# A change to a kernel

A Trainium2 kernel in raw Bass. Each change is traced through the code before it is run; then its result is given, and at the end why.

## The inputs

From the reference program:

~~~python
kernel_name = 'mk_gnn_resnorm_d1_gnn_r8_4d5555'
~~~

The reference program's inputs, by name, type and shape:

~~~text
x: float32 [12500, 128]
src: int32 [200000]
dst: int32 [200000]
edge_type_9: int32 [200000]
L0_gnn_W_msg: float32 [128, 128]
L0_gnn_b_msg: float32 [128]
L0_gnn_edge_embed: float32 [9, 128]
L0_gnn_W_ih: float32 [384, 128]
L0_gnn_W_hh: float32 [384, 128]
L0_gnn_b_ih: float32 [384]
L0_gnn_b_hh: float32 [384]
~~~

## The kernel

This version passes the check below. Parts that the changes do not touch are left out, as marked.

~~~python
import math
import concourse.bass as bass
from concourse import mybir
from contextlib import ExitStack
N, H, E, NT = 12500, 128, 200000, 9
P = 128
G = 4
TILES = 1564
ND = 3072
BN = 256
FB = 128
RUN = 16
NQ = ND // FB
CB0 = ND // BN
MOST = 4
HI = 98
HC = NT + HI
TAIL = N - (HI - 1) * P
SPREAD = math.sqrt(E * math.sqrt(ND / N) * (1 - math.sqrt(ND / N)))
T0 = int((E * math.sqrt(ND / N) - 4.5 * SPREAD) // (G * P)) * G
TC = int((E * math.sqrt(ND / N) + 4.5 * SPREAD) // P) + 2
NG = TILES - T0
GROUPS = NG // G
EP = TILES * P
W = 96
NB = 3
RING = 17
OB = 4
KB = 3 * OB
ROUNDS = TILES // RING
GP = 256
R = 4 * BN
NBLK = (N + BN - 1) // BN
ACC = N + 100
DUMP = N
EPS = 1e-5
MARGIN = 100.0
PARTS = 49
XU = 4
UNITS = -(-HI // XU)
PRE = 9
PER = 2
LEAD = 4
REST = 4
AHEAD = 3
SWITCH = 22
FIRST = 8
STEPS = (3, 4)
SHIFT = 3
XS = 3 * HI * H // 2
BW = HC * FB // 2
# ... lines 52 to 56 left out
ALU = mybir.AluOpType
ACT = mybir.ActivationFunctionType
AX = mybir.AxisListType.X
ET = mybir.EngineType
def place(rank):
    return N * (rank / E) ** 2
def width(g):
    r = min(E, T0 * P + 512 * (g + 1))
    nodes = 512 * 2.0 * N * r / (E * E)
    return min(W, 4 * math.ceil((nodes + 7.0 * math.sqrt(512.0) * nodes / 512 + 4) / 4))
def tiles_for(n, m):
    mean = E * (math.sqrt((n + m) / N) - math.sqrt(n / N))
    return math.ceil((mean + 5.5 * math.sqrt(mean) + 1) / P)
def windows_of(run):
    out, n = [], run * RUN
    while n < (run + 1) * RUN:
        m = max([1] + [k for k in range(2, MOST + 1) if n % RUN + k <= RUN and tiles_for(n, k) == 1])
        out.append((n, m, tiles_for(n, m)))
        n += m
    return out
def even_blocks():
    work = {r: sum(t for _, _, t in windows_of(r)) for r in range(ND // RUN)}
    blocks = [[] for _ in range(NQ)]
    for r in sorted(work, key=lambda r: -work[r]):
        room = [b for b in blocks if len(b) < FB // RUN]
        min(room, key=lambda b: sum(work[k] for k in b)).append(r)
    blocks.sort(key=lambda b: sum(work[k] for k in b))
    return [r for b in blocks[:1] + blocks[:0:-1] for r in b]
RUNS = even_blocks()
NODES = [r * RUN + k for r in RUNS for k in range(RUN)]
PLACE = {n: i for i, n in enumerate(NODES)}
DS = [(n, m, k, tiles) for r in RUNS for n, m, tiles in windows_of(r) for k in range(tiles)]
SLOTS_N = len(DS)
J = -(-SLOTS_N // P)
BANKS = ND // MOST
def pieces(e):
    n, m, _, _ = DS[e]
    out, d = [], 0
    while d < m:
        b, held = divmod(PLACE[n] + d, MOST)
        w = min(m - d, MOST - held)
        out.append((b, held, d, w))
        d += w
    return out
BANK_LAST = {b: e for e in range(SLOTS_N) for b, _, _, _ in pieces(e)}
def slot_table():
    thr = [float(n) for n, _, _, _ in DS] + [0.0] * (J * P - SLOTS_N)
    off = [float(P * k) for _, _, k, _ in DS] + [0.0] * (J * P - SLOTS_N)
    end = [float(n + m) if k == t - 1 else -1.0 for n, m, k, t in DS] + [-1.0] * (J * P - SLOTS_N)
    return [[t[j * P + p] for t in (thr, off, end) for j in range(J)] for p in range(P)]
STAGES = ("hh", "ms", "ih", "rz", "t2", "th", "yt", "turn", "bn", "sd", "ln")
SLOTS = (("hh", "ms"), ("ih", "rz"), (), ("t2", "th", "zero"), ("yt",), (), ("turn",), ("bn", "sd"), ("ln",))
# ... lines 109 to 128 left out
    def pick(g, top):
        if first and added >= 2 * (first[0] + 1):
            return first.pop(0)
        if main and (g >= GROUPS or top - MARGIN >= BN * (main[0] + 1)):
            return main.pop(0)
        return None
# ... lines 135 to 168 left out
        for _ in range(PER):
# ... lines 170 to 197 left out
TN = 3 * -(-J // 4)
ITEMS, LB, UB, LATE = schedule()
WG = [width(g) for g in range(GROUPS)]
ORDER = [it[2] for it in ITEMS if it[0] == "hh"]
POS = {b: i for i, b in enumerate(ORDER)}
STORES = [BN // RUN if b < CB0 else 1 for b in ORDER]
def stored(i):
    return 16 * sum(STORES[i % 2:i + 1:2])
def updates_before():
    n, start, out = 0, 0, {}
    for it in ITEMS:
        if it[0] in ("G", "end"):
            start = n
        if it[0] == "hh":
            out[("sums", it[1])] = start
        out[it] = n
        if it[0] == "wrap":
            start = n + 2
        n += {"GA": 1, "zero": 1, "wrap": 2}.get(it[0], 0)
    return out
BEFORE = updates_before()
def wing(i, slow):
    return 0 if slow or i < LATE else (i - LATE + 1) % 2
def before(i, slow):
    j = i - 1
    while j >= 0 and wing(j, slow) != wing(i, slow):
        j -= 1
    return j + 1
def gnn_kernel(nc, x, xT, srcT, dstT, typT, dstG, dstC, dstS, dstB, rec, srcA, typA, dstE, low, table,
               wmT, bmsg, emb, wihT, whhT, bih, bhh, out):
    ctx = ExitStack()
    with ctx:
        def sb(name, shape, dt=F32):
            return ctx.enter_context(nc.sbuf_tensor(name, shape, dt))
        def pb(name, shape):
            return ctx.enter_context(nc.psum_tensor(name, shape, F32))
        def sem(name):
            return ctx.enter_context(nc.semaphore(name))
        mem = sb("mem", [P, XS + 2 * (R + W) + 2 * BW])
        xs = mem[:, 0:XS].bitcast(BF16).rearrange("p (h c f) -> p h c f", c=3, h=HI)
        ring = mem[:, XS:XS + 2 * (R + W)].rearrange("p (a n) -> p a n", a=2)
        bw = [mem[:, XS + 2 * (R + W) + k * BW:XS + 2 * (R + W) + (k + 1) * BW] for k in range(2)]
        Bb = [b.bitcast(F16).rearrange("p (h d) -> p h d", h=HC) for b in bw]
# ... lines 241 to 246 left out
        def early(n):
            at[0] += n
            assert at[0] <= BW
            return bw[0][:, at[0] - n:at[0]]
# ... lines 251 to 280 left out
        ident = sb("ident", [P, P])
        nid = sb("nid", [P, P], BF16)
# ... lines 283 to 290 left out
        ohl = sb("ohl", [P, KB, P], BF16)
        sel = sb("sel", [P, NT, NT], BF16)
        tohs = sb("tohs", [P, NT])
        spare = sb("spare", [P, 1])
        mm = sb("mm", [P, 2, 2])
        den = sb("den", [P, 2, BN])
        wm = sb("wm", [P, H])
        em = sb("em", [NT, H])
        bmb = sb("bmb", [NT, H])
        wih = sb("wih", [P, 3 * H])
        whh = sb("whh", [P, 3 * H])
        bi = sb("bi", [P, 3])
        bh = sb("bh", [P, 3])
        bs = sb("bs", [P, 2])
        eps = sb("eps", [P, 1])
        xb = sb("xb", [P, 2, BN])
        arena = sb("arena", [P, 8 * BN])
        x1 = arena[:, :].rearrange("p (c n) -> p c n", c=4)
        temps = [arena[:, 0:6 * BN], mem[:, 0:6 * BN]]
        rzs = [a[:, 0:2 * BN].rearrange("p (a n) -> p a n", a=2) for a in temps]
        tns = [a[:, 2 * BN:5 * BN].rearrange("p (a n) -> p a n", a=3) for a in temps]
        yTs = [a[:, 5 * BN:6 * BN] for a in temps]
        yo = arena[:, 6 * BN:8 * BN].rearrange("p (a s h) -> p a s h", a=2, s=2)
        st = sb("st", [P, 2, 6])
        mv = sb("mv", [P, 2, 2])
        rs = sb("rs", [P, 2])
        sd = sb("sd", [P, 2])
        x_d = nc.dram_tensor("x_split", (N, 3 * H), BF16, kind="Internal").ap()
        g_d = nc.dram_tensor("g_scratch", (2 * GP,), F32, kind="Internal").ap()
        psb = pb("psb", [P, NB, 512])
        psf = pb("psf", [P, 512])
        psg = pb("psg", [P, 512])
        pA = pb("pA", [P, 512])
        pB = pb("pB", [P, 512])
        pC = pb("pC", [P, 512])
        xbank = [pA[:, :], pB[:, :], pC[:, :], psf[:, :]]
        banks = [(pA[:, :], pB[:, :], pC[:, :]), (psb[:, 0, :], psb[:, 1, :], psb[:, 2, :])]
        g2 = psg[:, 0:2 * W].rearrange("p (a w) -> p a w", a=2)
        g2s = psg[:, 0:2 * P].rearrange("p (a w) -> p a w", a=2)
        names = ("s_idx s_gl s_dt s_tl s_lb s_w s_io s_id s_d s_mg s_sg s_bg s_fl s_tab s_dc s_so "
                 "s_blk s_fine s_ptr s_rec s_bad s_sum s_prm s_tm s_te s_cp s_si s_st "
                 "s_used s_oh s_grp s_acc s_ok s_kd s_eb s_fd s_toh s_tr s_sl s_main "
                 "s_pm s_ms s_hh s_pg s_rz s_t2 s_n s_y s_pt s_mv s_sd s_ln s_xc s_p1 s_xe s_p2 s_xl s_xw s_nid").split()
        S = {n: sem(n) for n in names}
        s_g = [sem(f"s_g{i}") for i in range(RING)]
        s_xd = [sem(f"s_xd{i}") for i in range(4)]
        s_x = [sem(f"s_x{i}") for i in range(2)]
        s_o = [sem(f"s_o{i}") for i in range(2)]
        def xg32(slot):
            return xg[:, slot, 0:2 * H].bitcast(F32)
        def onehots(g):
            w = WG[g]
            f = ohs[:, g % AHEAD, 0:G * w]
            halves = f.bitcast(BF16).rearrange("p (g w k) -> p g w k", g=G, k=2)
            return f.rearrange("p (g w) -> p g w", g=G), halves[:, :, :, 1]
        def unit(u):
            return u * XU, min((u + 1) * XU, HI)
        def size(b):
            n = min(BN, N - b * BN)
            return b * BN, n, n // 2
        def read_flag(engine):
            return nc.values_load(flag[0:1, 0:1], engines=[engine], min_val=0, max_val=100,
                                  skip_runtime_bounds_check_because="a count of violated conditions")
        def store(sp, i):
            n0, n, q = size(ORDER[i])
            sp.wait_ge(S["s_ln"], i + 1)
            if ORDER[i] < CB0:
                for k in range(BN // RUN):
                    n, p = NODES[n0 + k * RUN], k * RUN // 2
                    sp.dma_start(out[n:n + RUN, :].rearrange("(p s) h -> p (s h)", s=2),
                                 yo[p:p + RUN // 2, i % 2, :, :].rearrange("p s h -> p (s h)")).then_inc(s_o[i % 2], 16)
            else:
                sp.dma_start(out[n0:n0 + n, :].rearrange("(p s) h -> p (s h)", s=2),
                             yo[0:q, i % 2, :, :].rearrange("p s h -> p (s h)")).then_inc(s_o[i % 2], 16)
        block = ctx.enter_context(nc.Block())
        @block.sync
        def _(sp):
# ... lines 368 to 373 left out
            def load_x(u):
                if u >= 4:
                    sp.wait_ge(S["s_p1"], u - 3)
                h0, h1 = unit(u)
                full = min(h1, HI - 1)
                sp.dma_start(x1[:, u % 4, 0:(full - h0) * H].rearrange("p (h f) -> p h f", f=H),
                             x[h0 * P:full * P, :].rearrange("(h p) f -> p h f", p=P)).then_inc(s_xd[u % 4], 16)
                if full < h1:
                    sp.dma_start(x1[0:TAIL, u % 4, (full - h0) * H:(h1 - h0) * H],
                                 x[full * P:N, :]).then_inc(s_xd[u % 4], 16)
# ... lines 384 to 393 left out
            def split_out(u):
                h0, h1 = unit(u)
                full = min(h1, HI - 1)
                sp.wait_ge(S["s_xl"], u + 1)
                sp.dma_start(x_d[h0 * P:full * P, :].rearrange("(h p) f -> p h f", p=P),
                             xs[:, h0:full, :, :].rearrange("p h c f -> p h (c f)")).then_inc(S["s_xw"], 16)
                if full < h1:
                    sp.dma_start(x_d[full * P:N, :],
                                 xs[0:TAIL, full, :, :].rearrange("p c f -> p (c f)")).then_inc(S["s_xw"], 16)
            with sp.If(bad == 0):
                for u in range(UNITS + 5):
# ... lines 405 to 408 left out
            for i, b in enumerate(ORDER):
                n0, n, q = size(b)
                if i >= 2:
                    sp.wait_ge(S["s_y"], i - 1)
                sp.dma_start(xb[:, i % 2, 0:n], xT[:, n0:n0 + n]).then_inc(s_x[i % 2], 16)
                if i >= 2:
                    store(sp, i - 2)
# ... lines 416 to 420 left out
        def _(pool):
            pool.iota(iota[:, :], [[1, MOST * HC]], base=0, channel_multiplier=0,
                      allow_small_or_imprecise_dtypes=True).then_inc(S["s_io"], 1)
            pool.iota(iotaF[:, :], [[1, W]], base=0, channel_multiplier=0,
                      allow_small_or_imprecise_dtypes=True).then_inc(S["s_io"], 1)
            pool.memset(ident[:, :], 0.0).then_inc(S["s_id"], 1)
            pool.wait_ge(S["s_id"], 1)
            pool.affine_select(out=ident[:, :], in_=ident[:, :], compare_op=ALU.not_equal, fill=1.0,
                               base=0, pattern=[[-1, P]], channel_multiplier=1).then_inc(S["s_id"], 1)
            pool.wait_ge(S["s_idx"], 16)
            def gather(p, split, idx=idx):
                if p >= RING:
                    pool.wait_ge(S["s_used"], p - RING + 1)
                pool.indirect_dma_start(
                    out=xg[:, p % RING, :] if split else xg32(p % RING), out_offset=None, in_=x_d if split else x,
                    in_offset=bass.IndirectOffsetOnAxis(ap=idx[:, p:p + 1], axis=0),
                ).then_inc(s_g[p % RING], 16)
# ... lines 438 to 465 left out
        def _(v):
            cnt = [0]
            def link(ins):
                cnt[0] += 1
                ins.then_inc(S["s_d"], 1)
                v.wait_ge(S["s_d"], cnt[0])
            def more(ins):
                cnt[0] += 1
                ins.then_inc(S["s_d"], 1)
            def settle():
                v.wait_ge(S["s_d"], cnt[0])
            v.wait_ge(S["s_id"], 2)
            v.tensor_scalar(pid[:, :], ident[:, :], 1.0, None, ALU.mult)
            v.tensor_scalar(nid[:, :], ident[:, :], -1.0, None, ALU.mult).then_inc(S["s_nid"], 1)
            v.wait_ge(S["s_dc"], 16)
            more(v.tensor_copy(coarse, coarseI))
# ... lines 482 to 514 left out
            v.wait_ge(S["s_tl"], 16)
            more(v.tensor_scalar(typ[:, :], typI, 0.0, float(NT - 1), ALU.max, ALU.min))
            v.wait_ge(S["s_dt"], 16)
            v.wait_ge(S["s_bg"], 16)
            link(v.tensor_scalar(gm[:, 0, 0:GROUPS], gm[:, 0, 0:GROUPS], float(ND), None, ALU.max))
            more(v.tensor_tensor(rel[:, :, :], dstI.rearrange("p (g t) -> p g t", t=G),
                                 gm[:, 0, 0:GROUPS].unsqueeze(2).to_broadcast([P, GROUPS, G]), ALU.subtract))
            v.wait_ge(S["s_lb"], 16)
            g0 = gm[0:1, 0, 0:GROUPS]
            def part(t, k, n):
                return t[:, k * GROUPS:k * GROUPS + n]
            more(v.tensor_scalar(vi[:, 1:2], coarse[0:1, T0:T0 + 1], float(ND), None, ALU.is_ge))
            more(v.tensor_scalar(vi[:, 2:3], coarse[0:1, TC - 1:TC], float(ND), None, ALU.is_lt))
            more(v.tensor_tensor(part(chk, 0, GROUPS), gm[0:1, 1, 0:GROUPS], g0, ALU.subtract))
            more(v.tensor_tensor(part(chk, 1, GROUPS), part(lbF, 0, GROUPS), g0, ALU.is_gt))
            more(v.tensor_tensor(part(chk, 2, GROUPS), part(lbF, 1, GROUPS), g0, ALU.is_lt))
            settle()
            link(v.tensor_tensor(part(chk, 0, GROUPS), part(chk, 0, GROUPS), part(lbF, 2, GROUPS), ALU.is_ge))
# ... lines 533 to 535 left out
            v.wait_ge(S["s_sum"], 1)
            link(v.tensor_reduce(vi[:, 3:4], psb[0:1, 0, 0:J + 1], AX, ALU.add))
            link(v.tensor_reduce(vi[:, 4:5], vi[:, 0:4], AX, ALU.add))
            v.tensor_scalar(flag[:, :], vi[:, 4:5], 100.0, None, ALU.min).then_inc(S["s_fl"], 1)
            over = chk[:, 0:GROUPS]
            for _ in range((N - ND) // R):
                link(v.tensor_scalar(over, g0, float(ND + R), float(R), ALU.is_ge, ALU.mult))
                link(v.tensor_tensor(g0, g0, over, ALU.subtract))
            more(v.tensor_scalar(gbI[:, :], g0, float(ND), None, ALU.subtract))
            v.wait_ge(S["s_w"], 16 * 7)
            more(v.tensor_tensor(em[:, :], em[:, :], bmb[:, :], ALU.add))
            link(v.tensor_tensor(bs[:, :], bi[:, 0:2], bh[:, 0:2], ALU.add))
            link(v.tensor_scalar(bs[:, 1:2], bs[:, 1:2], -1.0, None, ALU.mult))
            v.wait_ge(S["s_io"], 2)
            v.wait_ge(S["s_fl"], 1)
            bad = read_flag(ET.DVE)
            def final(kind, i, b, slow, seen):
                n0, n, q = size(b)
                k = wing(i, slow)
                _, pB, pC = banks[k]
                r = rzs[k][:, :, 0:n]
                yT = yTs[k]
                o = (n0 - ND) % R
                t = tns[k][:, :, 0:n]
                xx = xb[:, i % 2, 0:n]
                if kind == "t2":
                    v.wait_ge(S["s_rz"], 2 * i + 2)
                    v.wait_ge(S["s_pg"], i + 1)
                    link(v.scalar_tensor_tensor(out=t[:, 0, :], in0=pB[:, 0:n], scalar=bh[:, 2:3],
                                                in1=r[:, 0, :], op0=ALU.add, op1=ALU.mult))
                    v.tensor_tensor(t[:, 1, :], t[:, 0, :], pB[:, BN:BN + n], ALU.add).then_inc(S["s_t2"], 1)
                elif kind == "yt":
                    v.wait_ge(S["s_n"], i + 1)
                    link(v.tensor_tensor(t[:, 0, :], xx, t[:, 2, :], ALU.subtract))
                    link(v.tensor_tensor(t[:, 0, :], t[:, 0, :], r[:, 1, :], ALU.mult))
                    v.wait_ge(S["s_pg"], i + 1)
                    v.scalar_tensor_tensor(out=yT[:, 0:n], in0=xx, scalar=2.0, in1=t[:, 0, :],
                                           op0=ALU.mult, op1=ALU.subtract).then_inc(S["s_y"], 1)
                elif kind == "bn":
                    v.wait_ge(S["s_pt"], i + 1)
                    for s in range(2):
                        more(v.bn_stats(st[0:q, s, :], pC[0:q, BN + s * H:BN + (s + 1) * H]))
                    for s in range(2):
                        v.wait_ge(S["s_d"], cnt[0] - 1 + s)
                        ins = v.bn_aggr(mv[0:q, s, :], st[0:q, s, :])
                    ins.then_inc(S["s_mv"], 1)
                elif kind == "ln":
                    v.wait_ge(S["s_sd"], i + 1)
                    if i >= 2:
                        v.wait_ge(s_o[i % 2], stored(i - 2))
                    link(v.reciprocal(rs[0:q, :], sd[0:q, :]))
                    for s in range(2):
                        ins = v.tensor_scalar(yo[0:q, i % 2, s, :], pC[0:q, BN + s * H:BN + (s + 1) * H],
                                              mv[0:q, s, 0:1], rs[0:q, s:s + 1], ALU.subtract, ALU.mult)
                    ins.then_inc(S["s_ln"], 1)
                    v.wait_ge(S["s_ln"], i + 1)
                elif kind == "zero":
                    v.wait_ge(S["s_pm"], i + 1)
                    v.wait_ge(S["s_acc"], seen)
                    v.memset(ring[:, :, o:o + n], 0.0).then_inc(S["s_acc"], 1)
            linked = cnt[0]
            with v.If(bad == 0):
                settle()
                regs = {}
                def prepare(it):
                    if it[0] == "G":
# ... lines 602 to 605 left out
                        v.tensor_tensor(onehots(g)[0], rel[:, g, :].unsqueeze(2).to_broadcast([P, G, w]),
                                        iotaF[:, 0:w].unsqueeze(1).to_broadcast([P, G, w]), ALU.is_equal)
                        v.tensor_tensor(tohb[:, b, :, 0:NT],
                                        typ[:, g * G:g * G + G].unsqueeze(2).to_broadcast([P, G, NT]),
                                        iotaF[:, 0:NT].unsqueeze(1).to_broadcast([P, G, NT]),
                                        ALU.is_equal).then_inc(S["s_oh"], 1)
                    elif it[0] == "B":
                        a = it[1]
                        group = range(a, min(a + OB, SLOTS_N))
# ... lines 615 to 618 left out
                        for e in group:
                            w = DS[e][1] * HC
                            ins = v.tensor_scalar(ohk[:, e % KB, 0:w], iota[:, 0:w], key[:, e:e + 1], None, ALU.is_equal)
                        more(ins)
                        for e in group:
                            v.tensor_scalar(ohl[:, e % KB, :], iota[:, 0:P], lo[:, e:e + 1], None, ALU.is_equal)
# ... lines 625 to 627 left out
                        v.tensor_tensor(kinds[:, :, :, 0:NT],
                                        dtyp[:, a:a + k].unsqueeze(2).unsqueeze(3).to_broadcast([P, k, m, NT]),
                                        iota[:, 0:m * NT].rearrange("p (d t) -> p d t", t=NT).unsqueeze(1)
                                        .to_broadcast([P, k, m, NT]), ALU.is_equal).then_inc(S["s_ok"], 1)
                def dense_keys():
                    srcs, dsts, typs = (recI[:, :, :, c] for c in range(3))
# ... lines 634 to 646 left out
                def load_bases(table, at, k, hi):
                    _, vals = nc.values_load_multi_w_load_instructions(
                        table[0:1, at:at + k], engines=[ET.DVE], min_val=0, max_val=hi,
                        skip_runtime_bounds_check_because="the least destination of a group is a node")
                    return vals
# ... lines 652 to 686 left out
            with v.Else():
# ... lines 688 to 691 left out
                v.wait_ge(S["s_xe"], PRE - 1)
                v.wait_ge(S["s_xl"], PRE - 2)
                link(v.memset(mem[:, 0:2 * ACC], 0.0))
                v.wait_ge(S["s_st"], 16)
                link(v.tensor_scalar(slow_typ, slow_tI, 0.0, float(NT - 1), ALU.max, ALU.min))
                v.drain().then_inc(S["s_sl"], 1)
                with v.Fori(0, ROUNDS) as i:
                    for s in range(RING):
                        t = i * RING + s
                        v.wait_ge(S["s_tr"], t + 1)
                        v.tensor_tensor(tohs[:, :], slow_typ[:, bass.ds(t, 1)].to_broadcast([P, NT]),
                                        iotaF[:, 0:NT], ALU.is_equal).then_inc(S["s_toh"], 1)
                        v.wait_ge(S["s_tr"], t + 2)
                        v.memset(spare[:, :], 0.0)
# ... lines 706 to 713 left out
                v.drain().then_inc(S["s_main"], 1)
                for i, b in enumerate(ORDER):
                    for s in STAGES:
                        final(s, i, b, True, 0)
        @block.tensor
        def _(pe):
            def split(t):
                if t < UNITS:
                    h0, h1 = unit(t)
                    m = (h1 - h0) * H
                    pe.wait_ge(s_xd[t % 4], 16 * (t // 4 + 1) + (16 if h1 == HI else 0))
                    if t >= 4:
                        pe.wait_ge(S["s_xl"], t - 3)
                    pe.matmul(xbank[t % 4][:, 0:m], ident[:, :], x1[:, t % 4, 0:m], start=True, stop=True,
                              skip_group_check=True)
                    pe.wait_ge(S["s_xc"], t + 1)
                    pe.matmul(xbank[t % 4][:, 0:m], nid[:, :], xs[:, h0:h1, 0, :], start=False,
                              stop=True, skip_group_check=True).then_inc(S["s_p1"], 1)
                if 1 <= t <= UNITS:
                    h0, h1 = unit(t - 1)
                    m = (h1 - h0) * H
                    pe.wait_ge(S["s_xe"], t)
                    pe.matmul(xbank[(t - 1) % 4][:, 0:m], nid[:, :], xs[:, h0:h1, 1, :], start=False,
                              stop=True, skip_group_check=True).then_inc(S["s_p2"], 1)
            pe.wait_ge(S["s_id"], 2)
            pe.wait_ge(S["s_nid"], 1)
            for t in range(PRE):
                split(t)
            pe.wait_ge(S["s_bad"], 1)
            pe.matmul(psb[0:1, 0, 0:J + 1], one[:, :], badc[:, :], start=True, stop=True,
                      skip_group_check=True).then_inc(S["s_sum"], 1)
            pe.wait_ge(S["s_fl"], 1)
            bad = read_flag(ET.PE)
            def final(kind, i, b, slow, seen):
                n0, n, q = size(b)
                xx = xb[:, i % 2, 0:n]
                w = wing(i, slow)
                p = before(i, slow)
                pA, pB, pC = banks[w]
                yT = yTs[w]
                if kind == "hh":
                    if slow:
                        pe.wait_ge(S["s_main"], 1)
                    elif b < CB0:
                        pe.wait_ge(S["s_cp"], 2 * b + 2)
                    else:
                        pe.wait_ge(S["s_acc"], seen)
                    o = (n0 - ND) % R
                    sums = den[:, :, 0:n] if b < CB0 else ring[:, :, o:o + n]
                    if slow:
                        sums = whole[:, :, n0:n0 + n]
                    if p:
                        pe.wait_ge(S["s_ln"], p)
                    if i == 0 and not slow:
                        pe.wait_ge(S["s_xl"], UNITS)
                    if w and p == 0:
                        pe.wait_ge(S["s_eb"], BANKS)
                    parts = [(0, n, sums)]
                    if slow and b < CB0:
                        parts = [(k, RUN, whole[:, :, NODES[n0 + k]:NODES[n0 + k] + RUN]) for k in range(0, n, RUN)]
                    for k, m, sums in parts:
                        pe.matmul(pC[:, k:k + m], wm[:, :], sums[:, 0, :], start=True, stop=False,
                                  skip_group_check=True)
                        ins = pe.matmul(pC[:, k:k + m], em[:, :], sums[0:NT, 1, :], start=False, stop=True,
                                        skip_group_check=True)
                    ins.then_inc(S["s_pm"], 1)
                    pe.wait_ge(s_x[i % 2], 16 * (i // 2 + 1))
                    if p:
                        pe.wait_ge(S["s_rz"], 2 * p)
                        pe.wait_ge(S["s_t2"], p)
                    for k, (bank, o) in enumerate(((pA, 0), (pA, BN), (pB, 0))):
                        pe.matmul(bank[:, o:o + n], whh[:, k * H:(k + 1) * H], xx, start=(o == 0),
                                  stop=(k == 2), skip_group_check=True)
                elif kind == "ih":
                    pe.wait_ge(S["s_ms"], i + 1)
                    for k, (bank, o) in enumerate(((pA, 0), (pA, BN), (pB, BN))):
                        ins = pe.matmul(bank[:, o:o + n], wih[:, k * H:(k + 1) * H], yT[:, 0:n], start=False,
                                        stop=True, skip_group_check=True)
                    ins.then_inc(S["s_pg"], 1)
                elif kind == "turn":
                    pe.wait_ge(S["s_y"], i + 1)
                    yv = yT[:, 0:n].rearrange("f (p s) -> f s p", s=2)
                    for s in range(2):
                        ins = pe.transpose(pC[0:q, BN + s * H:BN + (s + 1) * H], yv[:, s, :], ident[:, :])
                    ins.then_inc(S["s_pt"], 1)
            with pe.If(bad == 0):
                pe.wait_ge(S["s_id"], 2)
                for it in ITEMS:
                    if it[0] == "G":
                        g = it[1]
                        w = WG[g]
                        oh, oh16 = onehots(g)
                        pe.wait_ge(S["s_oh"], g + 1)
                        if g:
                            pe.wait_ge(S["s_acc"], BEFORE[("GA", g - 1)] + 1)
                        for j in range(G):
                            p = g * G + j
                            pe.wait_ge(s_g[p % RING], 16 * (p // RING + 1))
                            if g < SWITCH:
                                ins = pe.matmul(g2[:, 0, 0:w], xg32(p % RING), oh[:, j, :], start=(j == 0),
                                                stop=(j == G - 1), skip_group_check=True)
                            else:
                                for c in range(3):
                                    ins = pe.matmul(g2[:, 0, 0:w], xg[:, p % RING, c * H:(c + 1) * H], oh16[:, j, :],
                                                    start=(j == 0 and c == 0), stop=(j == G - 1 and c == 2),
                                                    skip_group_check=True)
                            ins.then_inc(S["s_used"], 1)
                        for j in range(G):
                            ins = pe.matmul(g2[:, 1, 0:w], tohb[:, g % AHEAD, j, :], oh16[:, j, :], start=False,
                                            stop=(j == G - 1), skip_group_check=True)
                        ins.then_inc(S["s_grp"], 1)
                    elif it[0] == "X":
                        split(it[1])
                    elif it[0] == "T":
                        i = it[1]
                        if i == 0:
                            pe.wait_ge(S["s_prm"], 1)
                        if i >= NB:
                            pe.wait_ge(S["s_te"], i - NB + 1)
                        js = range(i // 3 * 4, min(J, i // 3 * 4 + 4))
                        for j in js:
                            ins = pe.matmul(psb[:, i % NB, (j % 4) * P:(j % 4 + 1) * P], pre[:, i % 3, j, :], pid[:, :],
                                            start=True, stop=True, skip_group_check=True)
                        ins.then_inc(S["s_tm"], 1)
                    elif it[0] == "B":
                        e = it[1]
                        _, _, k, tiles = DS[e]
                        if e % OB == 0:
                            pe.wait_ge(S["s_ok"], e // OB + 1)
                        for bank, held, d, m in pieces(e):
                            if bank >= NB and held == 0 and k == 0:
                                pe.wait_ge(S["s_eb"], bank - NB + 1)
                            ins = pe.matmul(psb[:, bank % NB, held * HC:(held + m) * HC], ohl[:, e % KB, :],
                                            ohk[:, e % KB, d * HC:(d + m) * HC], start=(k == 0), stop=(k == tiles - 1),
                                            skip_group_check=True)
                        ins.then_inc(S["s_kd"], 1)
                    elif it[0] == "F":
                        _, q, f = it
                        if f == 0:
                            pe.wait_ge(S["s_eb"], (q + 1) * FB // MOST)
                            if q == 0:
                                pe.wait_ge(S["s_xl"], UNITS)
                            else:
                                pe.wait_ge(S["s_cp"], q)
                        for h in range(HI * f // PARTS, HI * (f + 1) // PARTS):
                            kk = P if h < HI - 1 else TAIL
                            for c in range(3):
                                ins = pe.matmul(psf[:, 0:FB], xs[0:kk, h, c, :], Bb[q % 2][0:kk, NT + h, :],
                                                start=(h == 0 and c == 0), stop=(h == HI - 1 and c == 2),
                                                skip_group_check=True)
                        if f == PARTS - 1:
                            for t in range(NT):
                                ins = pe.matmul(psf[0:NT, FB:2 * FB], sel[:, t, :], Bb[q % 2][:, t, :], start=False,
                                                stop=(t == NT - 1), skip_group_check=True)
                            ins.then_inc(S["s_fd"], 1)
                    elif it[0] in STAGES:
                        final(*it, False, BEFORE[("sums", it[1])] if it[0] == "hh" else 0)
            with pe.Else():
                pe.wait_ge(S["s_id"], 2)
                pe.drain().then_inc(S["s_tr"], 1)
                with pe.Fori(0, ROUNDS) as i:
                    for s in range(RING):
# ... lines 876 to 878 left out
                        pe.wait_ge(S["s_sl"], t + 1)
                        pe.transpose(g2s[:, 0, :], xg32(s), ident[:, :]).then_inc(S["s_used"], 1)
                        pe.transpose(g2s[0:NT, 1, :], tohs[:, :], ident[:, :]).then_inc(S["s_tr"], 1)
                for i, b in enumerate(ORDER):
                    for s in STAGES:
                        final(s, i, b, True, 0)
        @block.scalar
        def _(act):
            act.dma_start(idx[:, :], srcT).then_inc(S["s_idx"], 16)
            act.dma_start(tab[:, :, :].rearrange("p k j -> p (k j)"), table).then_inc(S["s_tab"], 16)
            act.dma_start(wm[:, :], wmT).then_inc(S["s_w"], 16)
            act.dma_start(em[:, :], emb).then_inc(S["s_w"], 16)
            act.dma_start(bmb[:, :], bmsg.partition_broadcast(NT)).then_inc(S["s_w"], 16)
            act.dma_start(wih[:, :], wihT).then_inc(S["s_w"], 16)
            act.dma_start(whh[:, :], whhT).then_inc(S["s_w"], 16)
            act.dma_start(bi[:, :], bih).then_inc(S["s_w"], 16)
            act.dma_start(bh[:, :], bhh).then_inc(S["s_w"], 16)
            def split(t):
                if t < UNITS:
                    h0, h1 = unit(t)
                    act.wait_ge(s_xd[t % 4], 16 * (t // 4 + 1) + (16 if h1 == HI else 0))
                    act.copy(xs[:, h0:h1, 0, :], x1[:, t % 4, 0:(h1 - h0) * H].rearrange("p (h f) -> p h f", f=H)
                             ).then_inc(S["s_xc"], 1)
                for back, c, done, ready in ((1, 1, "s_xe", "s_p1"), (2, 2, "s_xl", "s_p2")):
                    if back <= t < UNITS + back:
                        h0, h1 = unit(t - back)
                        act.wait_ge(S[ready], t - back + 1)
                        act.copy(xs[:, h0:h1, c, :], xbank[(t - back) % 4][:, 0:(h1 - h0) * H]
                                 .rearrange("p (h f) -> p h f", f=H)).then_inc(S[done], 1)
            for t in range(PRE):
                split(t)
            act.wait_ge(S["s_fl"], 1)
            bad = read_flag(ET.Activation)
            def final(kind, i, b, slow):
                n0, n, q = size(b)
                w = wing(i, slow)
                p = before(i, slow)
                pA, _, pC = banks[w]
                rz, tn, msg = rzs[w], tns[w], yTs[w]
                if kind == "ms":
                    act.wait_ge(S["s_pm"], i + 1)
                    if p:
                        act.wait_ge(S["s_pt"], p)
                    if w and p == 0:
                        act.wait_ge(S["s_fd"], NQ)
                    act.copy(msg[:, 0:n], pC[:, 0:n]).then_inc(S["s_ms"], 1)
                elif kind == "rz":
                    act.wait_ge(S["s_pg"], i + 1)
                    if p:
                        act.wait_ge(S["s_y"], p)
                    for k in range(2):
                        act.activation(rz[:, k, 0:n], pA[:, k * BN:k * BN + n], ACT.Sigmoid,
                                       bias=bs[:, k:k + 1], scale=1.0 if k == 0 else -1.0).then_inc(S["s_rz"], 1)
                elif kind == "th":
                    act.wait_ge(S["s_t2"], i + 1)
                    act.activation(tn[:, 2, 0:n], tn[:, 1, 0:n], ACT.Tanh, bias=bi[:, 2:3]).then_inc(S["s_n"], 1)
                elif kind == "sd":
                    act.wait_ge(S["s_mv"], i + 1)
                    if i:
                        act.wait_ge(S["s_ln"], i)
                    act.activation(sd[0:q, :], mv[0:q, :, 1], ACT.Sqrt, bias=eps[0:q, 0:1]).then_inc(S["s_sd"], 1)
            with act.If(bad == 0):
                for it in ITEMS:
                    if it[0] == "X":
                        split(it[1])
                    elif it[0] == "T":
                        i = it[1]
                        js = range(i // 3 * 4, min(J, i // 3 * 4 + 4))
                        act.wait_ge(S["s_tm"], i + 1)
                        act.copy(prm[:, i % 3, js[0] * P:(js[-1] + 1) * P],
                                 psb[:, i % NB, 0:len(js) * P]).then_inc(S["s_te"], 1)
                    elif it[0] == "B":
                        e = it[1]
                        for bank, _, _, _ in pieces(e):
                            if BANK_LAST[bank] != e:
                                continue
                            q, n = bank * MOST // FB, bank * MOST % FB
                            act.wait_ge(S["s_kd"], e + 1)
                            if q >= 2 and n == 0:
                                act.wait_ge(S["s_fd"], q - 1)
                            act.copy(Bb[q % 2][:, :, n:n + MOST],
                                     psb[:, bank % NB, 0:MOST * HC].rearrange("p (d h) -> p h d", h=HC)
                                     ).then_inc(S["s_eb"], 1)
                    elif it[0] == "C":
                        q = it[1]
                        o = q % 2 * FB
                        act.wait_ge(S["s_fd"], q + 1)
                        if q >= 2:
                            act.wait_ge(S["s_pm"], POS[q // 2 - 1] + 1)
                        act.copy(den[0:NT, 1, o:o + FB], psf[0:NT, FB:2 * FB])
                        act.copy(den[:, 0, o:o + FB], psf[:, 0:FB]).then_inc(S["s_cp"], 1)
                    elif it[0] in STAGES:
                        final(*it, False)
            with act.Else():
                act.dma_start(slow_idx, srcA).then_inc(S["s_si"], 16)
                act.dma_start(slow_tI, typA).then_inc(S["s_st"], 16)
                for i, b in enumerate(ORDER):
                    for s in STAGES:
                        final(s, i, b, True)
def kernel(x, src, dst, edge_type_9, L0_gnn_W_msg, L0_gnn_b_msg, L0_gnn_edge_embed, L0_gnn_W_ih,
           L0_gnn_W_hh, L0_gnn_b_ih, L0_gnn_b_hh):
# ... lines 980 to 983 left out
    def lay(a):
        return np.ascontiguousarray(a)
    def turned(a, fill):
        a = np.asarray(a)
        return np.concatenate([a[cut:], np.full(EP - E, fill, a.dtype), a[:cut]])
    def by_tile(a, fill):
        return lay(turned(a, fill).reshape(TILES, P).T)
    def repeated(a, n):
        return np.concatenate([a, np.repeat(a[-1:], n - a.shape[0])])
# ... lines 993 to 996 left out
    def rows(a, fill, part):
        return lay(turned(a, fill)[part].reshape(-1, P).T)
# ... lines 999 to 1023 left out
    args = [nc.dram_tensor(f"in_{k}", a.shape, mybir.dt.from_np(a.dtype), kind="ExternalInput").ap()
            for k, a in arrays.items()]
    out = nc.dram_tensor("out_0", (N, H), F32, kind="ExternalOutput").ap()
# ... lines 1027 to 1030 left out
~~~

## The check

Each version is built for the chip and then run in the instruction-level simulator with its race detector on. The run must end, and the outputs must be finite and agree with the reference within bounds. A version can fail by a data race, a semaphore race, a deadlock, NaN or inf, wrong values, a read of memory that it has not written, or a refusal by the build. The simulator fills memory that was never written with NaN and refuses most reads of bytes that still belong to an earlier tile. The race detector takes semaphore waits and drains, with what follows from them, as order. Queue order serves between TensorE's matmuls and transposes, except in the row-tile case below; on another engine it does not order a compute instruction's write after an earlier compute instruction's read, whatever the distance. It also counts as data races, when nothing orders them, two engines on one PSUM bank and 32-partition quadrant, reads included; two matmuls from different row tiles of one tiling mode into one bank and quadrant; and two Pool instructions in which different Q7 cores both read or both write the same 16 partitions, the cores being counted from each operand's start partition. A wait on an engine's compute instruction covers its earlier compute instructions. Most reads of SBUF or PSUM bytes last written under another tensor's name are refused, padding included.

## Change 1, to the kernel above

~~~diff
--- before.py
+++ after.py
@@ -23,7 +23,7 @@
 GROUPS = NG // G
 EP = TILES * P
 W = 96
-NB = 3
+NB = 4
 RING = 17
 OB = 4
 KB = 3 * OB
@@ -322,9 +322,8 @@
         psg = pb("psg", [P, 512])
         pA = pb("pA", [P, 512])
         pB = pb("pB", [P, 512])
-        pC = pb("pC", [P, 512])
-        xbank = [pA[:, :], pB[:, :], pC[:, :], psf[:, :]]
-        banks = [(pA[:, :], pB[:, :], pC[:, :]), (psb[:, 0, :], psb[:, 1, :], psb[:, 2, :])]
+        xbank = [pA[:, :], pB[:, :], psf[:, :]]
+        banks = [(pA[:, :], pB[:, :]), (psb[:, 0, :], psb[:, 1, :])]
         g2 = psg[:, 0:2 * W].rearrange("p (a w) -> p a w", a=2)
         g2s = psg[:, 0:2 * P].rearrange("p (a w) -> p a w", a=2)
         names = ("s_idx s_gl s_dt s_tl s_lb s_w s_io s_id s_d s_mg s_sg s_bg s_fl s_tab s_dc s_so "
@@ -552,7 +551,7 @@
             def final(kind, i, b, slow, seen):
                 n0, n, q = size(b)
                 k = wing(i, slow)
-                _, pB, pC = banks[k]
+                pA, pB = banks[k]
                 r = rzs[k][:, :, 0:n]
                 yT = yTs[k]
                 o = (n0 - ND) % R
@@ -574,7 +573,7 @@
                 elif kind == "bn":
                     v.wait_ge(S["s_pt"], i + 1)
                     for s in range(2):
-                        more(v.bn_stats(st[0:q, s, :], pC[0:q, BN + s * H:BN + (s + 1) * H]))
+                        more(v.bn_stats(st[0:q, s, :], pA[0:q, s * H:(s + 1) * H]))
                     for s in range(2):
                         v.wait_ge(S["s_d"], cnt[0] - 1 + s)
                         ins = v.bn_aggr(mv[0:q, s, :], st[0:q, s, :])
@@ -585,7 +584,7 @@
                         v.wait_ge(s_o[i % 2], stored(i - 2))
                     link(v.reciprocal(rs[0:q, :], sd[0:q, :]))
                     for s in range(2):
-                        ins = v.tensor_scalar(yo[0:q, i % 2, s, :], pC[0:q, BN + s * H:BN + (s + 1) * H],
+                        ins = v.tensor_scalar(yo[0:q, i % 2, s, :], pA[0:q, s * H:(s + 1) * H],
                                               mv[0:q, s, 0:1], rs[0:q, s:s + 1], ALU.subtract, ALU.mult)
                     ins.then_inc(S["s_ln"], 1)
                     v.wait_ge(S["s_ln"], i + 1)
@@ -722,18 +721,18 @@
                     h0, h1 = unit(t)
                     m = (h1 - h0) * H
                     pe.wait_ge(s_xd[t % 4], 16 * (t // 4 + 1) + (16 if h1 == HI else 0))
-                    if t >= 4:
-                        pe.wait_ge(S["s_xl"], t - 3)
-                    pe.matmul(xbank[t % 4][:, 0:m], ident[:, :], x1[:, t % 4, 0:m], start=True, stop=True,
+                    if t >= 3:
+                        pe.wait_ge(S["s_xl"], t - 2)
+                    pe.matmul(xbank[t % 3][:, 0:m], ident[:, :], x1[:, t % 4, 0:m], start=True, stop=True,
                               skip_group_check=True)
                     pe.wait_ge(S["s_xc"], t + 1)
-                    pe.matmul(xbank[t % 4][:, 0:m], nid[:, :], xs[:, h0:h1, 0, :], start=False,
+                    pe.matmul(xbank[t % 3][:, 0:m], nid[:, :], xs[:, h0:h1, 0, :], start=False,
                               stop=True, skip_group_check=True).then_inc(S["s_p1"], 1)
                 if 1 <= t <= UNITS:
                     h0, h1 = unit(t - 1)
                     m = (h1 - h0) * H
                     pe.wait_ge(S["s_xe"], t)
-                    pe.matmul(xbank[(t - 1) % 4][:, 0:m], nid[:, :], xs[:, h0:h1, 1, :], start=False,
+                    pe.matmul(xbank[(t - 1) % 3][:, 0:m], nid[:, :], xs[:, h0:h1, 1, :], start=False,
                               stop=True, skip_group_check=True).then_inc(S["s_p2"], 1)
             pe.wait_ge(S["s_id"], 2)
             pe.wait_ge(S["s_nid"], 1)
@@ -749,7 +748,7 @@
                 xx = xb[:, i % 2, 0:n]
                 w = wing(i, slow)
                 p = before(i, slow)
-                pA, pB, pC = banks[w]
+                pA, pB = banks[w]
                 yT = yTs[w]
                 if kind == "hh":
                     if slow:
@@ -763,7 +762,7 @@
                     if slow:
                         sums = whole[:, :, n0:n0 + n]
                     if p:
-                        pe.wait_ge(S["s_ln"], p)
+                        pe.wait_ge(S["s_t2"], p)
                     if i == 0 and not slow:
                         pe.wait_ge(S["s_xl"], UNITS)
                     if w and p == 0:
@@ -772,29 +771,29 @@
                     if slow and b < CB0:
                         parts = [(k, RUN, whole[:, :, NODES[n0 + k]:NODES[n0 + k] + RUN]) for k in range(0, n, RUN)]
                     for k, m, sums in parts:
-                        pe.matmul(pC[:, k:k + m], wm[:, :], sums[:, 0, :], start=True, stop=False,
+                        pe.matmul(pB[:, BN + k:BN + k + m], wm[:, :], sums[:, 0, :], start=True, stop=False,
                                   skip_group_check=True)
-                        ins = pe.matmul(pC[:, k:k + m], em[:, :], sums[0:NT, 1, :], start=False, stop=True,
+                        ins = pe.matmul(pB[:, BN + k:BN + k + m], em[:, :], sums[0:NT, 1, :], start=False, stop=True,
                                         skip_group_check=True)
                     ins.then_inc(S["s_pm"], 1)
                     pe.wait_ge(s_x[i % 2], 16 * (i // 2 + 1))
+                    pe.matmul(pB[:, 0:n], whh[:, 2 * H:3 * H], xx, start=False, stop=True, skip_group_check=True)
                     if p:
-                        pe.wait_ge(S["s_rz"], 2 * p)
-                        pe.wait_ge(S["s_t2"], p)
-                    for k, (bank, o) in enumerate(((pA, 0), (pA, BN), (pB, 0))):
-                        pe.matmul(bank[:, o:o + n], whh[:, k * H:(k + 1) * H], xx, start=(o == 0),
-                                  stop=(k == 2), skip_group_check=True)
+                        pe.wait_ge(S["s_ln"], p)
+                    for k in range(2):
+                        pe.matmul(pA[:, k * BN:k * BN + n], whh[:, k * H:(k + 1) * H], xx, start=(k == 0),
+                                  stop=False, skip_group_check=True)
                 elif kind == "ih":
                     pe.wait_ge(S["s_ms"], i + 1)
                     for k, (bank, o) in enumerate(((pA, 0), (pA, BN), (pB, BN))):
-                        ins = pe.matmul(bank[:, o:o + n], wih[:, k * H:(k + 1) * H], yT[:, 0:n], start=False,
+                        ins = pe.matmul(bank[:, o:o + n], wih[:, k * H:(k + 1) * H], yT[:, 0:n], start=(k == 2),
                                         stop=True, skip_group_check=True)
                     ins.then_inc(S["s_pg"], 1)
                 elif kind == "turn":
                     pe.wait_ge(S["s_y"], i + 1)
                     yv = yT[:, 0:n].rearrange("f (p s) -> f s p", s=2)
                     for s in range(2):
-                        ins = pe.transpose(pC[0:q, BN + s * H:BN + (s + 1) * H], yv[:, s, :], ident[:, :])
+                        ins = pe.transpose(pA[0:q, s * H:(s + 1) * H], yv[:, s, :], ident[:, :])
                     ins.then_inc(S["s_pt"], 1)
             with pe.If(bad == 0):
                 pe.wait_ge(S["s_id"], 2)
@@ -853,17 +852,17 @@
                             pe.wait_ge(S["s_eb"], (q + 1) * FB // MOST)
                             if q == 0:
                                 pe.wait_ge(S["s_xl"], UNITS)
-                            else:
-                                pe.wait_ge(S["s_cp"], q)
+                            elif q >= 2:
+                                pe.wait_ge(S["s_cp"], q - 1)
                         for h in range(HI * f // PARTS, HI * (f + 1) // PARTS):
                             kk = P if h < HI - 1 else TAIL
                             for c in range(3):
-                                ins = pe.matmul(psf[:, 0:FB], xs[0:kk, h, c, :], Bb[q % 2][0:kk, NT + h, :],
+                                ins = pe.matmul(psf[:, q % 2 * 2 * FB:q % 2 * 2 * FB + FB], xs[0:kk, h, c, :], Bb[q % 2][0:kk, NT + h, :],
                                                 start=(h == 0 and c == 0), stop=(h == HI - 1 and c == 2),
                                                 skip_group_check=True)
                         if f == PARTS - 1:
                             for t in range(NT):
-                                ins = pe.matmul(psf[0:NT, FB:2 * FB], sel[:, t, :], Bb[q % 2][:, t, :], start=False,
+                                ins = pe.matmul(psf[0:NT, q % 2 * 2 * FB + FB:(q % 2 + 1) * 2 * FB], sel[:, t, :], Bb[q % 2][:, t, :], start=False,
                                                 stop=(t == NT - 1), skip_group_check=True)
                             ins.then_inc(S["s_fd"], 1)
                     elif it[0] in STAGES:
@@ -903,7 +902,7 @@
                     if back <= t < UNITS + back:
                         h0, h1 = unit(t - back)
                         act.wait_ge(S[ready], t - back + 1)
-                        act.copy(xs[:, h0:h1, c, :], xbank[(t - back) % 4][:, 0:(h1 - h0) * H]
+                        act.copy(xs[:, h0:h1, c, :], xbank[(t - back) % 3][:, 0:(h1 - h0) * H]
                                  .rearrange("p (h f) -> p h f", f=H)).then_inc(S[done], 1)
             for t in range(PRE):
                 split(t)
@@ -913,7 +912,7 @@
                 n0, n, q = size(b)
                 w = wing(i, slow)
                 p = before(i, slow)
-                pA, _, pC = banks[w]
+                pA, pB = banks[w]
                 rz, tn, msg = rzs[w], tns[w], yTs[w]
                 if kind == "ms":
                     act.wait_ge(S["s_pm"], i + 1)
@@ -921,7 +920,7 @@
                         act.wait_ge(S["s_pt"], p)
                     if w and p == 0:
                         act.wait_ge(S["s_fd"], NQ)
-                    act.copy(msg[:, 0:n], pC[:, 0:n]).then_inc(S["s_ms"], 1)
+                    act.copy(msg[:, 0:n], pB[:, BN:BN + n]).then_inc(S["s_ms"], 1)
                 elif kind == "rz":
                     act.wait_ge(S["s_pg"], i + 1)
                     if p:
@@ -961,12 +960,12 @@
                                      ).then_inc(S["s_eb"], 1)
                     elif it[0] == "C":
                         q = it[1]
-                        o = q % 2 * FB
+                        o, o2 = q % 2 * FB, q % 2 * 2 * FB
                         act.wait_ge(S["s_fd"], q + 1)
                         if q >= 2:
                             act.wait_ge(S["s_pm"], POS[q // 2 - 1] + 1)
-                        act.copy(den[0:NT, 1, o:o + FB], psf[0:NT, FB:2 * FB])
-                        act.copy(den[:, 0, o:o + FB], psf[:, 0:FB]).then_inc(S["s_cp"], 1)
+                        act.copy(den[0:NT, 1, o:o + FB], psf[0:NT, o2 + FB:o2 + 2 * FB])
+                        act.copy(den[:, 0, o:o + FB], psf[:, o2:o2 + FB]).then_inc(S["s_cp"], 1)
                     elif it[0] in STAGES:
                         final(*it, False)
             with act.Else():
~~~

### Trace

1. The diff, in order.
- `NB` 3 to 4: `psb` has four banks. It drives `bank % NB`, `i % NB`, and the `s_eb` and `s_te` thresholds.
- `pC` goes; `xbank` is `pA, pB, psf`, and `banks` holds pairs.
- DVE `final`: `bn` and `ln` read `pA[0:q, s*H:...]`.
- PE `split`: `% 3`, with `s_xl >= t-2` from t = 3.
- PE `hh`: message sums go to `pB[:, BN:]` behind `s_t2`; the third gate goes to `pB[:, 0:n]`; `pA` is written behind `s_ln`.
- PE `ih`: the k = 2 matmul has `start=True`. `turn` writes `pA`.
- PE `F`: `psf` halves by `q % 2`; the wait is `s_cp >= q-1` for q >= 2.
- ACT: `split` uses `% 3`; `ms` reads `pB[:, BN:BN+n]`; `C` reads the matching half of `psf`.

2. Space. The tensors are `psb` 4, `psf` 1, `psg` 1, `pA` 1, `pB` 1, which is 8 banks of 2 KiB, exactly the 8 per partition. The former set was 3 + 5 = 8. Every `pC` user printed has been renamed, and ACT and DVE now unpack two names from two-element tuples. No build refusal appears here.

3. The three-bank split rotation. At t = 3 PE reuses bank 0 and waits `s_xl >= 1`. ACT increments `s_xl` for unit 0 in its `split(2)`, after `s_p2 >= 1`, which PE posts in `split(1)`. ACT's `split(2)` also needs `s_xd`, and `s_p1 >= 2` from PE `split(1)`. No cycle.
- At t = 24, the last unit (UNITS = ceil(98/4) = 25), the wait is `s_xl >= 22`, covering unit 21, which used bank 21 % 3 = 0, the same as 24 % 3.
- `x1` remains four-deep on both sides, with `load_x` waiting `s_p1 >= u-3`. Unit t's correction matmuls reach its bank before any reuse. Closed by `pe.wait_ge(S["s_xl"], t - 2)`.

4. `NB = 4` in `B`. Banks 0 to 3 need no `s_eb`; bank 4 waits `s_eb >= 1`, bank 767 waits `s_eb >= 764`. The previous occupant of bank b's slot is b-4, whose ACT copy posts count b-3, so the threshold matches. For `T`, item 4 waits `s_te >= 1`, again item 0's copy. `pre` and `prm` are still indexed by `i % 3`; the DVE key code that writes `pre` is left out, and is not guessed at. Whether the omitted schedule depends on `NB` is likewise not shown.

5. Accumulation bits in `pB`. Message matmul `start=True` clears the bank's bits and writes `pB[:, 256:512]`; the `em` matmul adds there. Then the third gate with `start=False` finds clear bits in columns 0 to 255 and overwrites. In `ih`, k = 2 with `start=True` clears bits again but, by the Trainium skill's PSUM page, not data, so columns 0 to 255 keep the hidden gate while columns 256 to 511 receive the input gate afresh. The values are right.
- In the slow branch the 16-column parts each issue `start=True`; finished parts keep their data, so they survive as well.

6. `pA` reuse. `rz` reads both halves of `pA`; `t2` waits `s_rz >= 2i+2`, and `turn` waits `s_y >= i+1`, later in that chain. Thus the transpose cannot overwrite live gates. The next user waits `s_ln >= p` before writing `pA`. That covers the `bn` reads too, since they precede `ln` on DVE and the `s_mv`/`s_sd` chain completes first. `pA` closes.

7. Can the `ms` copy overlap a PE write of `pB`? PE issues, for i = 0:
- `ins = pe.matmul(pB[:, BN + k:...], em...)` then `ins.then_inc(S["s_pm"], 1)`, making `s_pm` 1;
- `pe.wait_ge(s_x[i % 2], 16 * (i // 2 + 1))`, which is `s_x[0] >= 16`, a DMA count;
- `pe.matmul(pB[:, 0:n], whh[:, 2 * H:3 * H], xx, start=False, ...)`, all 128 partitions of `pB`.
ACT issues `act.wait_ge(S["s_pm"], i + 1)` = 1, then `act.copy(msg[:, 0:n], pB[:, BN:BN + n])`. Both become eligible after the same event.

8. Is there an edge between them? PE's first wait on the copy is `pe.wait_ge(S["s_ms"], i + 1)` in `ih`, after the gate matmul. The gate matmul increments nothing, and `s_pm` sits on the instruction before it; a wait covers earlier instructions of the engine, not that later one. The `s_x` wait orders PE after an SP DMA only. SP's load waits for `s_y >= i-1` when i >= 2, which speaks of block i-2, never of ACT's `ms` for block i. So neither order is enforced.
- For a middle block i = 10 the same pair stands: `s_pm >= 11` on ACT, `s_x[0] >= 96` on PE. ACT's extra `s_pt >= p` concerns an older block. For the last block, i = 48, n is 12500 - 48*256 = 212 if it is block 48, and the pair still shares the bank.

9. Do disjoint columns excuse it? `pB` is one 512-column fp32 tensor, one 2 KiB bank. The matmul writes columns 0 to n-1 and ACT reads 256 to 255+n in every quadrant. The PSUM page says that two engines in one bank and 32-partition quadrant collide, even on disjoint columns, and that guarding must be by bank × quadrant. Formerly the message was in `pC` while the gates went to `pA` and `pB`, so the overlap was between different banks. Wing 1 repeats the fault in `psb[:, 1, :]`. This is a failure regardless of item order.

10. The same question for `psf`. F(1) no longer waits `s_cp`; it waits `s_eb >= 64`. C(0) reads columns 0 to 255 of `psf` while F(1) writes 256 to 511, one bank. Only an ACT order that puts C(0) ahead of the 64th `s_eb` copy would cover it; that order is set in the omitted `schedule`. It is a possible second conflict, left open.

11. Does anything stop the run sooner? `hh` formerly waited `s_ln >= p` before its first matmul; it now waits the earlier `s_t2 >= p`, then the same `s_ln >= p` before `pA`. No new later event is awaited, so no cycle is seen. `pB` and the `psf` halves are written before their reads, so no NaN source shows.

12. Weighing: the certain fault is the unordered PE write and ACT read of `pB` after `s_pm`; the `psf` pair is possible and of the same kind. The forecast is that the race detector reports a PSUM bank conflict.

Verdict before the run: it fails with a data race (chance of passing: 4 in 100).

### Result

The version failed with a data race.

~~~text
PsumBankConflict: PSUM bank conflict (core 0): Activation READ(pB) and the earlier PE WRITE(pB) both use PSUM bank 7, partitions 0-31, and nothing orders them: the earlier instruction is PE instruction #383 and engine Activation is only synchronized with PE instructions through #382.
Prior Instruction I-21304 :  PE Matmult wait:S[s_x0]>=16 out=[dt.float32@pB_set:[[512, 128], [1, 256]]] in=[dt.float32@xb_set:[[512, 128], [1, 256]], dt.float32@whh_set+256:[[384, 128], [1, 128]]] start_tensor_calc=False stop_tensor_calc=True tile_size=(128, 128) tile_position=(0, 0) 
Current Instruction I-37657 : ACT TensorCopy wait:S[s_pm]>=1 out=[dt.float32@arena_set+1280:[[2048, 128], [1, 256]]] in=[dt.float32@pB_set+256:[[512, 128], [1, 256]]]  update:S[s_ms]++1
~~~

## Trying a fix

Steps 7 to 9: PE #383 is the `whh` matmul into `pB`, behind `s_x0` 16; ACT's `ms` copy waits `s_pm` 1, covering PE only through #382. The matmul must precede `s_pm`. Step 10's `psf` pair needs `s_cp` q back.

~~~diff
--- before.py
+++ after.py
@@ -771,4 +771,6 @@
                     if slow and b < CB0:
                         parts = [(k, RUN, whole[:, :, NODES[n0 + k]:NODES[n0 + k] + RUN]) for k in range(0, n, RUN)]
+                    pe.wait_ge(s_x[i % 2], 16 * (i // 2 + 1))
+                    pe.matmul(pB[:, 0:n], whh[:, 2 * H:3 * H], xx, start=True, stop=True, skip_group_check=True)
                     for k, m, sums in parts:
                         pe.matmul(pB[:, BN + k:BN + k + m], wm[:, :], sums[:, 0, :], start=True, stop=False,
@@ -777,6 +779,4 @@
                                         skip_group_check=True)
                     ins.then_inc(S["s_pm"], 1)
-                    pe.wait_ge(s_x[i % 2], 16 * (i // 2 + 1))
-                    pe.matmul(pB[:, 0:n], whh[:, 2 * H:3 * H], xx, start=False, stop=True, skip_group_check=True)
                     if p:
                         pe.wait_ge(S["s_ln"], p)
@@ -853,6 +853,6 @@
                             if q == 0:
                                 pe.wait_ge(S["s_xl"], UNITS)
-                            elif q >= 2:
-                                pe.wait_ge(S["s_cp"], q - 1)
+                            else:
+                                pe.wait_ge(S["s_cp"], q)
                         for h in range(HI * f // PARTS, HI * (f + 1) // PARTS):
                             kk = P if h < HI - 1 else TAIL
~~~

The hidden gate now lands before `s_pm`, so the `ms` copy covers it. The message's `start=True` clears bits only, so columns 0 to 255 keep the gate. F(q) follows C(q-1), as in the passing kernel. The new risk is that `s_pm` now waits for the `xb` load, but, once SP is in its loop over `ORDER`, that needs only `s_y` of block i-2 and stores through i-3. Omitted lines that depend on `NB` remain a smaller risk. Chance of passing: 85 in 100.

The patched version passed the check.

The run confirms the patched version in the simulator; it was not run on a chip. Moving the gate matmul cures the `pB` fault, giving up its overlap with the `ms` copy. "The matmul must precede `s_pm`" is too strong: waiting `s_ms` before it would also order the pair. Whether the left-out schedule allows that wait without a deadlock is not shown. That `psf` "needs `s_cp` q back" guesses at the left-out schedule. No run tested that hunk alone; it gives up overlapping F(q) with C(q-1) and keeps the halves.

## Why change 1 failed

The rule that decides the case is the PSUM page's, and the check's too: two engines in one bank and 32-partition quadrant conflict even on disjoint columns, unless something orders them. A wait on `s_pm` covers PE's instructions up to the one that increments it, and none after.

A chip would be harmed when the two overlap: the PSUM page gives `PSUM_COLLISION`, status 1004, and wrong data for the reader. In the kernel before change 1, the message lay in `pC` and the gates in `pA` and `pB`.

The trace in hindsight. The forecast before the first run was right. Steps 7 to 9 decided it and name the pair in the message.

Step 10 is false in "Only an ACT order that puts C(0) ahead of the 64th `s_eb` copy would cover it". Any PE wait before F(1) on an ACT increment that follows C(0) would also cover it, such as a higher `pe.wait_ge(S["s_eb"], bank - NB + 1)` in a `B` item. Its threshold 64 is right. Which waits come first depends on the left-out schedule, so whether that `psf` pair races is not settled by the runs shown. The patched version does not have it: `pe.wait_ge(S["s_cp"], q)` is back.

Step 9 is too strong in "regardless of item order". An ACT wait before `ms` on a PE increment that follows the gate matmul would order the pair, and the item order is left out. The message shows that no such wait stood before the copy it names.

The eight-bank sum of step 2 is settled by the build. The rotations of steps 3 and 4, with their left-out users, are settled for the simulator by the patched version, as far as its run reaches them.

To carry over. When a change packs two results into one PSUM bank, check that the increment releasing another engine's read sits on or after the last matmul into that bank and quadrant before the producer next waits for the reader; disjoint columns do not excuse the overlap.
